# A change to a kernel

A Trainium2 kernel in raw Bass. Each change is traced through the code before it is run; then its result is given, and at the end why.

## The inputs

From the reference program:

~~~python
kernel_name = 'mk_adaln_d1_jaxref_r4_d2d41f'
~~~

The reference program's inputs, by name, type and shape:

~~~text
L0_attn_X: float32 [4, 512, 512]
L0_attn_W_in: float32 [512, 1536]
L0_attn_b_in: float32 [1536]
L0_attn_W_out: float32 [512, 512]
L0_attn_b_out: float32 [512]
L0_attn_gamma: float32 [512]
L0_attn_beta: float32 [512]
L0_ffn_W_up: float32 [512, 512]
L0_ffn_W_down: float32 [512, 512]
L0_ffn_W_gate: float32 [8, 512]
L0_ffn_W_expert: float32 [512, 512]
L0_c: float32 [4, 512]
L0_wmod: float32 [512, 3072]
~~~

## The kernel

This version passes the check below. Parts that the changes do not touch are left out, as marked.

~~~python
import concourse.bass as bass
from concourse import mybir
from contextlib import ExitStack
P = 128
B, S, D = 4, 512, 512
NT = S // P
NC = D // P
ROT = D // 4
NE = 8
NCOMP = 6
EPS = 1e-5
MIN_GATE = 0.25
IDENTITY_WEIGHT = 0.5
COL_GAMMA, COL_BETA, COL_BQ, COL_C, COL_WG = 0, NC, 2 * NC, 3 * NC, 3 * NC + NC * B
# ... lines 15 to 25 stand in the diff
SMALL_BANK = 7
def build(nc, X, cols, ident, rot, w, wmod, brow, out):
# ... lines 28 to 33 left out
    x_batch = X.rearrange("b (t p) d -> b p t d", p=P)
    out_batch = out.rearrange("b (t p) d -> b p t d", p=P)
    ROW_CA, ROW_SA, ROW_GA, ROW_GB = range(4)
    mod_rows = nc.dram_tensor("mod_rows", (4, B, D), f32, kind="Internal").ap()
    ctx = ExitStack()
    with ctx:
        def sb(name, shape, dt=f32):
            return ctx.enter_context(nc.sbuf_tensor(name, shape, dt))
        def sem(name):
            return ctx.enter_context(nc.semaphore(name))
        w_hi = sb("w_hi", [P, 4, NC, D], f32r)
        w_lo = sb("w_lo", [P, 4, NC, D], f32r)
        wg_r = sb("wg_r", [P, NC, 2 * NE], f32r)
        stage = sb("stage", [P, 2, NC * D])
        t_hi = sb("t_hi", [P, 2, NC, S], f32r)
        t_lo = sb("t_lo", [P, 2, NC, S], f32r)
        g_hi = sb("g_hi", [P, NC, S], f32r)
        g_lo = sb("g_lo", [P, NC, S], f32r)
        xs = sb("xs", [P, B * NT * D])
        hb = sb("hb", [P, 2, NT, D])
        z = sb("z", [P, NT, D])
        ca_bc = sb("ca_bc", [P, D])
        sa_bc = sb("sa_bc", [P, D])
        gate_bc = sb("gate_bc", [P, B * D])
        bkv_bc = sb("bkv_bc", [P, 2, D])
        bo_bc = sb("bo_bc", [P, D])
        rot_sb = sb("rot_sb", [P, NT, 2 * ROT])
        v_sb = sb("v_sb", [P, 2, D])
        es = v_sb
        prod = sb("prod", [P, D + 2 * ROT])
# ... lines 64 to 72 stand in the diff
        xnm = sb("xnm", [P, NT])
        fold = cross[:].rearrange("p (i r) -> p i r", i=2)
# ... lines 75 to 82 stand in the diff
        xmn = sb("xmn", [P, NT])
        xss = sb("xss", [P, NT])
        xst = sb("xst", [P, NT, 6])
        xmv = sb("xmv", [P, NT, 2])
        xve = sb("xve", [P, NT])
        xrs = sb("xrs", [P, NT])
# ... lines 89 to 97 left out
        xjunk = sb("xjunk", [P, D], mybir.dt.bfloat16)
        a_col = sb("a_col", [P, NC])
# ... lines 100 to 105 stand in the diff
        tex = sb("tex", [P, NT, 2])
        tsum = sb("tsum", [P, NT])
        trec = sb("trec", [P, NT])
        trw = sb("trw", [P, NT, 2])
        rsum = sb("rsum", [P, NT])
        ps = ctx.enter_context(nc.psum_tensor("ps", [P, 8, 512], f32))
# ... lines 112 to 117 stand in the diff
        wkv_in = [[sem(f"wkv_in{k}{i}") for i in range(2)] for k in range(NC)]
        w_in = [sem(f"w_in{i}") for i in range(7)]
        row_out = sem("row_out")
        ca_in = sem("ca_in")
        ga_in = sem("ga_in")
        gb_in = [sem(f"gb_in{b}") for b in range(B)]
        cst = sem("cst")
        c_exp = sem("c_exp")
        c_steps = sem("c_steps")
# ... lines 127 to 132 stand in the diff
        wlo_q = sem("wlo_q")
        wlo_k, wlo_v = sem("wlo_k"), sem("wlo_v")
# ... lines 135 to 141 stand in the diff
        bc_ps = sem("bc_ps")
        afold = sem("afold")
        xst_s, xmv_s, xve_s, xrs_s = (sem(n) for n in ("xst_s", "xmv_s", "xve_s", "xrs_s"))
        xnm_s = sem("xnm_s")
        xn_s = sem("xn_s")
        scaled0_s = sem("scaled0_s")
        scaled_s = sem("scaled_s")
        h1_s = sem("h1_s")
        hst_s, hmv_s, hve_s, hrs_s, hnm_s = (sem(n) for n in ("hst_s", "hmv_s", "hve_s", "hrs_s", "hnm_s"))
        z_s = sem("z_s")
        t_ps, t_full, t_his, t_los = (sem(n) for n in ("t_ps", "t_full", "t_his", "t_los"))
# ... lines 153 to 172 left out
        def wait(eng, s, v):
            if v > 0:
                eng.wait_ge(s, v)
        def tok(b, t):
            return slice((b * NT + t) * D, (b * NT + t + 1) * D)
        def x_slot(b):
            return xs[:, b * NT * D:(b + 1) * NT * D]
        def h_row_of(g, t):
            return hb[:, g % 2, t, :]
# ... lines 182 to 189 left out
            return None
        N_CONST = 3 * 16
# ... lines 192 to 229 stand in the diff
                sp.dma_start(ca_bc[:], mod_rows[ROW_CA, b:b + 1, :].to_broadcast([P, D])).then_inc(ca_in, 16)
                sp.dma_start(sa_bc[:], mod_rows[ROW_SA, b:b + 1, :].to_broadcast([P, D])).then_inc(ca_in, 16)
            def load_gate_b(b):
                sp.wait_ge(x2_dve, b * 2 + 2)
                sp.wait_ge(x2_pool, b * 2 + 2)
# ... lines 235 to 253 stand in the diff
            load_modulation(2)
            load_modulation(3)
# ... lines 256 to 258 left out
            sp.dma_start(w_raw[6], w[6]).then_inc(w_in[6], 16)
            load_gate_b(B - 1)
            for i in range((B - 1) * NT):
                sp.wait_ge(out_s, i + 1)
                sp.dma_start(out_rows[i], xs[:, i * D:(i + 1) * D]).then_inc(out_dma, 16)
            for i, (t, part, _) in enumerate(LAST_PARTS):
                sp.wait_ge(last_out, i + 1)
                sp.dma_start(out_rows[(B - 1) * NT + t][:, part], xs[:, tok(B - 1, t)][:, part]).then_inc(out_dma, 16)
            sp.wait_ge(out_dma, ((B - 1) * NT + len(LAST_PARTS)) * 16)
        @block.gpsimd
        def _(pool):
            def power(dst, src, n, s):
# ... lines 271 to 286 stand in the diff
                wait(pool, wgt_s, n - 1)
                power(rnm[:, t % 2, :], nsq[:, t % 2, :], 2, rnm_s)
                pool.wait_ge(rnm_s, n + 1)
                wait(pool, kacc, n - 1)
                nc.gpsimd.tensor_tensor(wgt[:, t % 2:t % 2 + 1], rnm[:, t % 2, 0:1], rnm[:, t % 2, 1:2],
                                        ALU.mult).then_inc(wgt_s, 1)
            def x2_out(b, t):
                pool.wait_ge(o_y, b * NT + t + 1)
                h = h_row_of(b, t)
                nc.gpsimd.tensor_tensor(h, h, gate_bc[:, b * D:(b + 1) * D], ALU.mult).then_inc(og_pool, 1)
                pool.wait_ge(og_pool, b * 2 + t - 1)
                nc.gpsimd.tensor_tensor(xs[:, tok(b, t)], xs[:, tok(b, t)], h, ALU.add).then_inc(x2_pool, 1)
            def base(g, t):
                pool.wait_ge(z_s, g * NT + t + 1)
# ... lines 301 to 307 stand in the diff
                    pool.wait_ge(ca_in, g * 32)
                nc.gpsimd.tensor_tensor(h_row_of(g, t), z[:, t, :], ca_bc[:], ALU.mult).then_inc(scaled_s, 1)
            def attention(b):
                if b == 0:
# ... lines 312 to 318 stand in the diff
                    weight(b, 1)
                    scale_rows(1, 3)
                    rstd_h(1, 0, 2)
                    weight(b, 2)
                    rstd_h(1, 2, 2)
# ... lines 324 to 343 left out
                if b == 0:
                    pool.wait_ge(const_in, N_CONST)
# ... lines 346 to 350 left out
                        base(b + 1, t)
                else:
# ... lines 353 to 361 stand in the diff
            rstd_h(B + 1, 0, NT)
            x2_out(B - 1, 2)
            x2_out(B - 1, 3)
            low_part(6, whi, (5,) * NC, wlo_down)
            for g in range(B + 2, 2 * B):
                rstd_h(g, 0, NT)
        @block.scalar
        def _(act):
            def split_hi(i):
                act.wait_ge(w_in[i], 16)
# ... lines 372 to 375 left out
                nc.scalar.activation(w_hi[:, W_ORDER[i]].rearrange("p k n -> p (k n)"), w_raw[i], ACT.Copy).then_inc(whi, 1)
            def norm_sums(b, t):
                n = b * NT + t
                wait(act, rnm_s, n - 1)
                k_rows, v_rows = ps[:, kv_pair(b, t)[0], :], v_sb[:, t % 2, :]
                for i, (src, ready) in enumerate(((k_rows, kb_s), (v_rows, kv_sb))):
                    act.wait_ge(ready, n + 1)
# ... lines 383 to 393 stand in the diff
                                         accum_out=xsum[:, t:t + 1]).then_inc(xsum_s, 1)
            def x_squares(g):
                act.wait_ge(xmn_s, g - 1)
                for t in range(NT):
                    act.wait_ge(xsum_s, (g - 2) * 2 * NT + NT + t)
                    nc.scalar.activation(xjunk[:], xs[:, tok(g, t)], ACT.Square, bias=xmn[:, t:t + 1],
# ... lines 400 to 406 stand in the diff
            def normalise(g, t0, n):
                act.wait_ge(hnm_s, g * NT + t0 + n)
                if t0 == 0:
                    wait(act, t_ps, g * NC)
                for t in range(t0, t0 + n):
                    src = h_row_of(g, t) if g < B else xs[:, tok(g - B, t)]
                    nc.scalar.activation(z[:, t, :], src, ACT.Identity, bias=hnm[:, t:t + 1],
                                         scale=hrs[:, t:t + 1]).then_inc(z_s, 1)
            def t_evac(g, c):
                n = g * NC + c
                act.wait_ge(t_ps, n + 1)
                whole = ps[:, T_BANKS[c % 2], :]
                if g >= B:
                    j = (g - B) * NC + c
                    scale, bias = cb_col[:, j:j + 1], sb_col[:, j:j + 1]
# ... lines 422 to 428 stand in the diff
                act.wait_ge(q_ps, n + 1)
                if c == 0:
                    act.wait_ge(ab_sb, b + 1)
                whole = ps[:, Q_BANKS[c], :]
                nc.scalar.activation(whole, whole, ACT.Identity,
                                     bias=ab_col[:, c:c + 1], scale=a_col[:, c:c + 1]).then_inc(q_full, 1)
                act.wait_ge(q_full, n + 1)
                nc.scalar.activation(g_hi[:, c, :], whole, ACT.Copy).then_inc(q_his, 1)
            def u_evac(b, c):
                act.wait_ge(u_ps, b * NC + c + 1)
                nc.scalar.activation(g_hi[:, c, :], ps[:, U_BANKS[c % 2], :], ACT.Relu).then_inc(u_his, 1)
            def e_evac(b, t):
# ... lines 441 to 445 left out
                else:
                    wait(act, d_y, (b * NT + t - 2) * 2 + 1)
                nc.scalar.activation(es[:, t % 2, :], ps[:, E_BANKS[t], :], ACT.Copy,
                                     scale=rsum[:, t:t + 1]).then_inc(es_s, 1)
            def attention(b):
# ... lines 451 to 454 left out
                if b == 0:
                    normalise_x(1)
                elif b + 2 < B:
                    x_sums(b + 2)
# ... lines 459 to 464 stand in the diff
                elif b < B - 1:
                    normalise(b + 1, 0, 2)
                norm_sums(b, 2)
                if b == 0:
                    normalise(1, 0, 2)
                    normalise(1, 2, 2)
                elif b < B - 1:
                    normalise(b + 1, 2, 2)
# ... lines 473 to 477 left out
                for c in range(NC):
                    t_evac(b + 1, c)
                if b + 2 < B:
                    normalise_x(b + 2)
            act.wait_ge(col_in, 16)
# ... lines 483 to 498 stand in the diff
                last = b == B - 1
                act.wait_ge(lg_ps, b + 1)
                nc.scalar.activation(lgt, ps[0:2 * NE, SMALL_BANK, :], ACT.Copy).then_inc(lg_t, 1)
# ... lines 502 to 523 left out
        def _(dve):
            v = nc.vector
            def split_lo(i):
                dve.wait_ge(whi, 4)
                r = W_ORDER[i]
                v.tensor_tensor(w_lo[:, r].rearrange("p k n -> p (k n)"), w_raw[i],
                                w_hi[:, r].rearrange("p k n -> p (k n)").bitcast(f32), ALU.subtract).then_inc(wlo, 1)
            def split_lo_out(k):
                dve.wait_ge(whi, 2)
# ... lines 533 to 539 stand in the diff
                for t in range(NT):
                    dve.wait_ge(xst_s, g * NT + t + 1)
                    v.bn_aggr(xmv[:, t, :], xst[:, t, :]).then_inc(xmv_s, 1)
                dve.wait_ge(xmv_s, g * NT + NT)
                v.tensor_scalar(xve[:], xmv[:, :, 1], EPS, None, ALU.add).then_inc(xve_s, 1)
            def x_mean(g):
                dve.wait_ge(xsum_s, (g - 2) * 2 * NT + NT)
                v.tensor_scalar(xmn[:], xsum[:], -1.0 / D, None, ALU.mult).then_inc(xmn_s, 1)
            def x_var(g):
                dve.wait_ge(xsum_s, (g - 1) * 2 * NT)
# ... lines 550 to 556 stand in the diff
                    dve.wait_ge(xmn_s, g - 1)
                    v.tensor_tensor(xnm[:], xmn[:], xrs[:], ALU.mult).then_inc(xnm_s, 1)
# ... lines 559 to 572 stand in the diff
            def x2_rows(g, t):
# ... lines 574 to 576 left out
                v.bn_stats(hst[:, t, :], xs[:, tok(g - B, t)]).then_inc(hst_s, 1)
            def h_aggr(g, t0, n):
                for t in range(t0, t0 + n):
                    dve.wait_ge(hst_s, g * NT + t + 1)
                    v.bn_aggr(hmv[:, t, :], hst[:, t, :]).then_inc(hmv_s, 1)
                dve.wait_ge(hmv_s, g * NT + t0 + n)
                v.tensor_scalar(hve[:, t0:t0 + n], hmv[:, t0:t0 + n, 1], EPS, None, ALU.add).then_inc(hve_s, n)
            def h_shift(g, t0, n):
# ... lines 585 to 590 stand in the diff
                                ALU.subtract).then_inc(t_los, 1)
            def kv_rows(b, t):
# ... lines 593 to 595 left out
                v.tensor_tensor(ps[:, k_bank, :], ps[:, k_bank, :], bkv_bc[:, 0, :], ALU.add).then_inc(kb_s, 1)
                wait(dve, nsq_s, (n - 1) * 2)
                v.tensor_tensor(v_sb[:, t % 2, :], ps[:, v_bank, :], bkv_bc[:, 1, :], ALU.add).then_inc(kv_sb, 1)
            def kv_products(b, t):
# ... lines 600 to 603 left out
                v.tensor_tensor(cross[:, 0:ROT], k[:, 0:ROT], val[:, ROT:2 * ROT], ALU.mult).then_inc(kcross, 1)
                v.tensor_tensor(cross[:, ROT:2 * ROT], k[:, ROT:2 * ROT], val[:, 0:ROT], ALU.mult).then_inc(kcross, 1)
                wait(dve, kacc, n)
                v.tensor_tensor(prod[:, 0:D], k, val, ALU.mult).then_inc(kprod, 1)
                dve.wait_ge(kcross, n * 2 + 2)
                v.tensor_tensor(prod[:, D + ROT:D + 2 * ROT], cross[:, 0:ROT], cross[:, ROT:2 * ROT],
                                ALU.add).then_inc(krot, 1)
                dve.wait_ge(kprod, n + 1)
                v.tensor_tensor(prod[:, D:D + ROT], prod[:, 0:ROT], prod[:, ROT:2 * ROT], ALU.subtract).then_inc(krot, 1)
# ... lines 613 to 643 left out
            def o_evac(b, t):
# ... lines 645 to 648 left out
                v.tensor_tensor(h, ps[:, O_BANKS[t], :], h, ALU.add).then_inc(o_y, 1)
            def x2_out(b, t):
                dve.wait_ge(o_y, b * NT + t + 1)
                h = h_row_of(b, t)
                v.tensor_tensor(h, h, gate_bc[:, b * D:(b + 1) * D], ALU.mult).then_inc(og_dve, 1)
                dve.wait_ge(og_dve, b * 2 + t + 1)
                v.tensor_tensor(xs[:, tok(b, t)], xs[:, tok(b, t)], h, ALU.add).then_inc(x2_dve, 1)
# ... lines 656 to 662 left out
            def attention(b):
# ... lines 664 to 666 left out
                        q_split(b - 1, c)
# ... lines 668 to 679 stand in the diff
                        x_mean(b + 2)
                kv_sum(b, 0)
                if 0 < b < B - 1:
                    h_row(b + 1, 0)
                    h_row(b + 1, 1)
# ... lines 685 to 692 left out
                if 0 < b < B - 1:
                    h_stats(b + 1, 0)
                    h_stats(b + 1, 1)
                    h_row(b + 1, 2)
                    h_row(b + 1, 3)
                    h_stats(b + 1, 2)
# ... lines 699 to 704 stand in the diff
                    h_stats(1, 1)
                    h_aggr(1, 0, 2)
                    x_mean(2)
                else:
                    h_shift(B, 0, NT)
# ... lines 710 to 713 left out
                if b == 0:
                    h_shift(1, 0, 2)
                    h_row(1, 2)
                    h_row(1, 3)
                    h_stats(1, 2)
                    h_stats(1, 3)
                    h_aggr(1, 2, 2)
# ... lines 721 to 726 stand in the diff
                kv_rows(b, 3)
                kv_products(b, 3)
                t_split(b + 1, 0)
                t_split(b + 1, 1)
# ... lines 731 to 733 left out
                    x_var(2)
                t_split(b + 1, 2)
                t_split(b + 1, 3)
                if b == 0:
                    x_shift(2)
                    for k in range(NC):
                        split_lo_out(k)
            v.memset(half[:, 0:1], 1.0).then_inc(cst, 1)
# ... lines 742 to 807 stand in the diff
                    dve.wait_ge(ga_in, B * 16)
            def routing(b):
                dve.wait_ge(lg_ps2, b + 1)
                v.tensor_copy(lg2[:], ps[:, SMALL_BANK, 0:NT * 2 * NE].rearrange("p (t e) -> p t e", t=NT)).then_inc(lg_s, 1)
                dve.wait_ge(lg_s, b * 2 + 1)
                v.tensor_tensor(lg[:], lg2[:, :, 0:NE], lg2[:, :, NE:2 * NE], ALU.add).then_inc(lg_s, 1)
# ... lines 814 to 817 left out
                v.tensor_tensor(tdif[:], top8[:, :, 0:2], top8[:, :, 0:1].to_broadcast([P, NT, 2]),
                                ALU.subtract).then_inc(top_s, 1)
            def routing_sum(b):
                dve.wait_ge(ex_s, b + 1)
                v.tensor_tensor(tsum[:], tex[:, :, 0], tex[:, :, 1], ALU.add).then_inc(lg_sum, 1)
# ... lines 823 to 825 left out
                v.tensor_tensor(trw[:], tex[:], trec[:].rearrange("p (t o) -> p t o", o=1).to_broadcast([P, NT, 2]),
                                ALU.mult).then_inc(lg_sum, 1)
                dve.wait_ge(lg_sum, b * 3 + 3)
                v.tensor_tensor(rsum[:], trw[:, :, 0], trw[:, :, 1], ALU.add).then_inc(rsum_s, 1)
# ... lines 830 to 840 left out
            def d_evac_last(i):
                t, part, bank = LAST_PARTS[i]
# ... lines 843 to 857 left out
            def ffn(b):
                last = b == B - 1
# ... lines 860 to 896 left out
        def _(pe):
            mm = nc.tensor.matmul
            def three(dst, l_hi, l_lo, r_hi, r_lo, start, stop):
                mm(dst, l_hi, r_hi, start=start, stop=False)
                mm(dst, l_hi, r_lo, start=False, stop=False)
                return mm(dst, l_lo, r_hi, start=False, stop=stop)
            def mod_row(bank, src, sems):
                for k in range(NC):
                    pe.wait_ge(sems[k % len(sems)], 16)
# ... lines 906 to 918 stand in the diff
                wait(pe, t_los, g * NC + c - 1)
                for t in range(NT):
                    last = nc.tensor.transpose(ps[:, T_BANKS[c % 2], t * P:(t + 1) * P], z[:, t, c * P:(c + 1) * P], idn[:])
                last.then_inc(t_ps, 1)
            def kv_tile(b, t):
# ... lines 924 to 927 left out
                if b > 0 and t == 2:
# ... lines 929 to 935 stand in the diff
                        if t == 0:
                            pe.wait_ge(split, k + 1)
                        last = three(ps[:, bank, :], hi, lo, w_hi[:, r, k, :], w_lo[:, r, k, :], k == 0, k == NC - 1)
                last.then_inc(kv_ps, 1)
            def feature_chunk(g, bank, r, c, s):
                for k in range(NC):
                    last = three(ps[:, bank, :], w_hi[:, r, k, c * P:(c + 1) * P], w_lo[:, r, k, c * P:(c + 1) * P],
                                 t_hi[:, g % 2, k, :], t_lo[:, g % 2, k, :], k == 0, k == NC - 1)
                last.then_inc(s, 1)
            def a_sums(b):
                pe.wait_ge(afold, b * 3 + 3)
                pe.wait_ge(t_los, (b + 1) * NC + 3)
# ... lines 948 to 951 left out
                mm(a[:, 3:4], acc[:, 3 * P:4 * P], half[:, 0:1], start=True, stop=True).then_inc(a_ps, 1)
            def out_rows_of(b):
                for t in range(NT):
                    for k in range(NC):
# ... lines 956 to 958 left out
                        done = three(ps[:, O_BANKS[t], :], g_hi[:, k, t * P:(t + 1) * P], g_lo[:, k, t * P:(t + 1) * P],
                                     w_hi[:, WO, k, :], w_lo[:, WO, k, :], k == 0, k == NC - 1)
                    done.then_inc(o_ps, 1)
            def attention(b):
# ... lines 963 to 973 stand in the diff
                        pe.wait_ge(kv_sb, b * NT + 3)
                        pe.wait_ge(kprod, b * NT + 3)
                    feature_chunk(b, Q_BANKS[c], WQ, c, q_ps)
# ... lines 977 to 981 left out
                        transposes(b + 1, 3)
# ... lines 983 to 1002 stand in the diff
                for k in range(NC):
                    if b == 0 and t == 0:
                        pe.wait_ge(wlo_expert, k + 1)
                    done = three(ps[:, E_BANKS[t], :], t_hi[:, b % 2, k, t * P:(t + 1) * P], t_lo[:, b % 2, k, t * P:(t + 1) * P],
                                 w_hi[:, WEXP, k, :], w_lo[:, WEXP, k, :], k == 0, k == NC - 1)
                done.then_inc(e_ps, 1)
            def ffn(b):
                last = b == B - 1
                pe.wait_ge(t_los, (b + B) * NC + NC)
# ... lines 1012 to 1060 left out
def layout(inputs):
# ... lines 1062 to 1067 left out
    w_in = a["L0_attn_W_in"].reshape(D, 3, D)[:, :, perm]
# ... lines 1069 to 1071 left out
    wmod = a["L0_wmod"].reshape(D, NCOMP, D)
# ... lines 1073 to 1099 left out
~~~

## The check

Each version is built for the chip and then run in the instruction-level simulator with its race detector on. The run must end, and the outputs must be finite and agree with the reference within bounds. A version can fail by a data race, a semaphore race, a deadlock, NaN or inf, wrong values, a read of memory that it has not written, or a refusal by the build. The simulator fills memory that was never written with NaN and refuses most reads of bytes that still belong to an earlier tile.

## Change 1, to the kernel above

~~~diff
--- before.py
+++ after.py
@@ -15,11 +15,12 @@
 COLS = COL_WG + NC * NE
 WK, WV, WQ, WO = range(4)
 WUP, WEXP, WDOWN = WK, WV, WQ
-X_PAIR, Y_PAIR = (0, 1), (2, 3)
-Q_BANKS = (4, 5, 2, 3)
-O_BANKS = (4, 5, 2, 3)
+X_PAIR, Y_PAIR = (2, 3), (0, 1)
+Q_BANKS = (4, 5, 0, 1)
+O_BANKS = (4, 5, 0, 1)
 U_BANKS = (4, 5)
-E_BANKS = (0, 1, 2, 3)
+E_BANKS = (2, 3, 0, 1)
+MOD_BANK, MODT_BANK = 4, 5
 D_BANKS = (4, 5)
 T_BANKS = (6, 7)
 SUM_BANK = 6
@@ -64,9 +65,7 @@
         cross = sb("cross", [P, 2 * ROT])
         acc = sb("acc", [P, D + 2 * ROT])
         rows = v_sb[0:B]
-        sign = gate_bc[0:B, 0:2 * D].rearrange("p (a d) -> p a d", a=2)
-        gate_rows = hb[0:B, 1, 0:2]
-        gate_abs = hb[0:B, 1, 2:4]
+        mod_raw, mod_abs, mod_sign, gate_rows = (xs[:, ((B - 1) * NT + i) * D:((B - 1) * NT + i + 1) * D] for i in range(4))
         col = sb("col", [P, COLS])
         idn = sb("idn", [P, P])
         half = sb("half", [P, 2])
@@ -75,8 +74,7 @@
         pair = sb("pair", [P, 2, ROT])
         ones = pair[0:1, 0, :]
         expo = sb("expo", [P, NT])
-        sc = sb("sc", [P, NC * B])
-        sc_t = sb("sc_t", [P, 3, NC * B])
+        sc = sb("sc", [P, NC * B + 32 - B])
         cb_col = sb("cb_col", [P, B * NC])
         sb_col = sb("sb_col", [P, B * NC])
         xsum = sb("xsum", [P, NT])
@@ -100,6 +98,7 @@
         ab_col = sb("ab_col", [P, NC])
         lgt = prod[0:2 * NE, 0:S]
         lg2 = sb("lg2", [P, NT, 2 * NE])
+        sc_t = lg2[:, 0:3, :]
         lg = sb("lg", [P, NT, NE])
         top8 = sb("top8", [P, NT, 8])
         tdif = sb("tdif", [P, NT, 2])
@@ -112,6 +111,7 @@
         col_in = sem("col_in")
         const_in = sem("const_in")
         x_in = sem("x_in")
+        x0_in = [sem(f"x0_in{i}") for i in range(2)]
         wm_in = [sem(f"wm_in{i}") for i in range(NCOMP)]
         ca_w = [sem(f"ca_w{k}") for k in range(NC)]
         sa_w = [sem(f"sa_w{k}") for k in range(NC)]
@@ -127,6 +127,10 @@
         wg_hi_s = sem("wg_hi_s")
         mod_ps = sem("mod_ps")
         mod_sb = sem("mod_sb")
+        mod_row_s = sem("mod_row_s")
+        sign_s, gate_s = sem("sign_s"), sem("gate_s")
+        modt_ps, col_sb = sem("modt_ps"), sem("col_sb")
+        t0_full = sem("t0_full")
         whi_k, whi_v = sem("whi_k"), sem("whi_v")
         whi = sem("whi")
         wlo = sem("wlo")
@@ -135,7 +139,7 @@
         wlo_out = sem("wlo_out")
         wlo_expert, wlo_down = sem("wlo_expert"), sem("wlo_down")
         ident_in = sem("ident_in")
-        g2_s = sem("g2_s")
+        abs_s = sem("abs_s")
         gate_out = sem("gate_out")
         lg_t = sem("lg_t")
         lg_ps2 = sem("lg_ps2")
@@ -192,38 +196,30 @@
         HALF = D // 2
         LAST_PARTS = [(0, slice(0, D), 4), (1, slice(0, D), 5), (2, slice(0, D), 6), (3, slice(0, HALF), 7), (3, slice(HALF, D), 4)]
         W_ORDER = (WK, WV, WQ, WO, WUP, WEXP, WDOWN)
+        MODS = ((2, x_slot(3)), (5, gate_bc[:]), (4, stage[:, 0, :]), (3, stage[:, 1, :]))
         w_raw = (stage[:, 0, :], stage[:, 1, :], x_slot(2), stage[:, 0, :], stage[:, 1, :], stage[:, 0, :], stage[:, 1, :])
         @block.sync
         def _(sp):
             sp.dma_start(col[:], cols).then_inc(col_in, 16)
             for k in range(NC):
                 sp.dma_start(x_slot(2)[:, k * D:(k + 1) * D], wmod[1][:, k * D:(k + 1) * D]).then_inc(ca_w[k], 16)
-            sp.dma_start(x_slot(0).rearrange("p (t d) -> p t d", t=NT), x_batch[0]).then_inc(x_in, 16)
+            for i in range(2):
+                sp.dma_start(x_slot(0)[:, 2 * i * D:2 * (i + 1) * D].rearrange("p (t d) -> p t d", t=2),
+                             x_batch[0][:, 2 * i:2 * i + 2, :]).then_inc(x0_in[i], 16)
             for k in range(NC):
                 sp.dma_start(x_slot(3)[:, k * D:(k + 1) * D], wmod[0][:, k * D:(k + 1) * D]).then_inc(sa_w[k], 16)
-            sp.dma_start(x_slot(1), wmod[2]).then_inc(wm_in[2], 16)
-            sp.dma_start(gate_bc[:], wmod[4]).then_inc(wm_in[4], 16)
             sp.dma_start(idn[:], ident).then_inc(ident_in, 16)
-            sp.wait_ge(mod_ps, 1)
-            sp.dma_start(x_slot(2), wmod[5]).then_inc(wm_in[5], 16)
-            sp.wait_ge(mod_ps, 2)
-            sp.dma_start(x_slot(3), wmod[3]).then_inc(wm_in[3], 16)
             for k in range(NC):
                 for i in range(2):
                     sp.dma_start(w_raw[i][:, k * D:(k + 1) * D], w[i][:, k * D:(k + 1) * D]).then_inc(wkv_in[k][i], 16)
-            sp.wait_ge(mod_ps, 5)
-            sp.dma_start(w_raw[2], w[2]).then_inc(w_in[2], 16)
             sp.wait_ge(mod_sb, 2)
             sp.dma_start(mod_rows[ROW_CA], rows[:, 0, :]).then_inc(row_out, 16)
             sp.dma_start(mod_rows[ROW_SA], rows[:, 1, :]).then_inc(row_out, 16)
-            sp.wait_ge(mod_sb, 5)
-            sp.dma_start(mod_rows[ROW_GA], gate_rows[:, 0, :]).then_inc(gate_out, 16)
-            sp.dma_start(mod_rows[ROW_GB], gate_rows[:, 1, :]).then_inc(gate_out, 16)
             sp.dma_start(bkv_bc[:].rearrange("p a d -> p (a d)"), brow[0:1, 0:2 * D].to_broadcast([P, 2 * D])).then_inc(const_in, 16)
             sp.dma_start(rot_sb[:], rot).then_inc(const_in, 16)
-            sp.dma_start(bo_bc[:], brow[0:1, 2 * D:3 * D].to_broadcast([P, D])).then_inc(const_in, 16)
             def load_x(b):
-                sp.wait_ge(x_in, b * 16)
+                if b > 1:
+                    sp.wait_ge(x_in, (b - 1) * 16)
                 sp.dma_start(x_slot(b).rearrange("p (t d) -> p t d", t=NT), x_batch[b]).then_inc(x_in, 16)
             def load_modulation(b):
                 sp.wait_ge(h1_s, b * NT)
@@ -235,19 +231,30 @@
                 sp.dma_start(gate_bc[:, b * D:(b + 1) * D],
                              mod_rows[ROW_GB, b:b + 1, :].to_broadcast([P, D])).then_inc(gb_in[b], 16)
             load_x(1)
+            sp.wait_ge(mod_ps, 2)
+            sp.dma_start(MODS[0][1], wmod[MODS[0][0]]).then_inc(wm_in[MODS[0][0]], 16)
             sp.wait_ge(row_out, 32)
             load_modulation(1)
+            sp.dma_start(MODS[1][1], wmod[MODS[1][0]]).then_inc(wm_in[MODS[1][0]], 16)
+            sp.dma_start(w_raw[2], w[2]).then_inc(w_in[2], 16)
+            sp.wait_ge(wlo_k, NC)
+            sp.dma_start(MODS[2][1], wmod[MODS[2][0]]).then_inc(wm_in[MODS[2][0]], 16)
+            sp.wait_ge(wlo_v, NC)
+            sp.dma_start(MODS[3][1], wmod[MODS[3][0]]).then_inc(wm_in[MODS[3][0]], 16)
+            sp.dma_start(bo_bc[:], brow[0:1, 2 * D:3 * D].to_broadcast([P, D])).then_inc(const_in, 16)
+            sp.wait_ge(mod_ps, 3)
+            sp.dma_start(w_raw[3], w[3]).then_inc(w_in[3], 16)
+            sp.wait_ge(gate_s, 1)
+            sp.dma_start(mod_rows[ROW_GA], gate_rows[0:B, :]).then_inc(gate_out, 16)
+            sp.dma_start(mod_rows[ROW_GB], gate_rows[32:32 + B, :]).then_inc(gate_out, 16)
             sp.wait_ge(gate_out, 32)
             for b in range(B):
                 sp.dma_start(gate_bc[:, b * D:(b + 1) * D],
                              mod_rows[ROW_GA, b:b + 1, :].to_broadcast([P, D])).then_inc(ga_in, 16)
-            sp.wait_ge(wlo_k, NC)
-            sp.dma_start(w_raw[3], w[3]).then_inc(w_in[3], 16)
             sp.wait_ge(wlo_q, NC)
             load_x(2)
-            sp.wait_ge(mod_ps, 6)
+            sp.wait_ge(modt_ps, 1)
             load_x(3)
-            sp.wait_ge(wlo_v, NC)
             sp.dma_start(w_raw[4], w[4]).then_inc(w_in[4], 16)
             sp.wait_ge(wlo_out, NC)
             sp.dma_start(w_raw[5], w[5]).then_inc(w_in[5], 16)
@@ -271,16 +278,23 @@
                 nc.gpsimd.tensor_tensor(dst, src, expo[:, 0:n], ALU.pow).then_inc(s, 1)
             def rstd_x(g):
                 pool.wait_ge(xve_s, g + 1)
+                if g == 1:
+                    pool.wait_ge(h1_s, NT)
                 power(xrs[:], xve[:], NT, xrs_s)
             def rstd_h(g, t0, n):
                 pool.wait_ge(hve_s, g * NT + t0 + n)
                 wait(pool, z_s, g * NT)
                 nc.gpsimd.tensor_tensor(hrs[:, t0:t0 + n], hve[:, t0:t0 + n], expo[:, 0:n], ALU.pow).then_inc(hrs_s, n)
+            def low_chunk(i, k, s):
+                nc.gpsimd.tensor_tensor(w_lo[:, W_ORDER[i], k, :], w_raw[i][:, k * D:(k + 1) * D],
+                                        w_hi[:, W_ORDER[i], k, :].bitcast(f32), ALU.subtract).then_inc(s, 1)
             def low_part(i, hi_ready, counts, s):
                 for k in range(NC):
                     pool.wait_ge(hi_ready, counts[k])
-                    nc.gpsimd.tensor_tensor(w_lo[:, W_ORDER[i], k, :], w_raw[i][:, k * D:(k + 1) * D],
-                                            w_hi[:, W_ORDER[i], k, :].bitcast(f32), ALU.subtract).then_inc(s, 1)
+                    low_chunk(i, k, s)
+            def low_kv(i, k):
+                pool.wait_ge(whi_v if i else whi_k, k + 1)
+                low_chunk(i, k, wlo_v if i else wlo_k)
             def weight(b, t):
                 n = b * NT + t
                 pool.wait_ge(nsq_s, n * 2 + 2)
@@ -301,7 +315,7 @@
                 h = h_row_of(g, t)
                 nc.gpsimd.tensor_tensor(h, h, bo_bc[:], ALU.add).then_inc(base_s, 1)
             def scale_rows(g, t):
-                pool.wait_ge(xn_s, g * NT + t + 1)
+                pool.wait_ge(xn_s, (g - 1) * NT + t + 1)
                 if g >= 2:
                     pool.wait_ge(x2_dve if t < 2 else x2_pool, (g - 2) * 2 + t % 2 + 1)
                 if t == 0:
@@ -312,7 +326,6 @@
                     rstd_x(1)
                 weight(b, 0)
                 if b == 0:
-                    pool.wait_ge(gate_out, 32)
                     scale_rows(1, 0)
                     scale_rows(1, 1)
                     scale_rows(1, 2)
@@ -353,9 +366,16 @@
                     low_part(5, whi, (3,) * NC, wlo_expert)
             pool.wait_ge(cst, 4)
             rstd_x(0)
-            rstd_h(0, 0, 2)
-            rstd_h(0, 2, 2)
-            low_part(0, whi_k, (1, 2, 3, 4), wlo_k)
+            low_kv(0, 0)
+            low_kv(1, 0)
+            rstd_h(0, 0, 1)
+            low_kv(0, 1)
+            rstd_h(0, 1, 1)
+            low_kv(1, 1)
+            rstd_h(0, 2, 1)
+            low_kv(0, 2)
+            rstd_h(0, 3, 1)
+            low_kv(1, 2)
             low_part(2, whi, (1,) * NC, wlo_q)
             for b in range(B):
                 attention(b)
@@ -383,11 +403,22 @@
                     wait(act, nsq_s, n * 2 + i)
                     nc.scalar.activation(sqj[:], src, ACT.Square,
                                          accum_out=nsq[:, t % 2, i:i + 1]).then_inc(nsq_s, 1)
-            def split_hi_k(k):
-                act.wait_ge(wkv_in[k][0], 16)
-                nc.scalar.activation(w_hi[:, WK, k, :], w_raw[0][:, k * D:(k + 1) * D], ACT.Copy).then_inc(whi_k, 1)
+            def split_hi_kv(i, k):
+                act.wait_ge(wkv_in[k][i], 16)
+                nc.scalar.activation(w_hi[:, W_ORDER[i], k, :], w_raw[i][:, k * D:(k + 1) * D],
+                                     ACT.Copy).then_inc(whi_v if i else whi_k, 1)
+            def t0_evac(t):
+                act.wait_ge(t_ps, t + 1)
+                bank = ps[:, T_BANKS[t % 2], :]
+                for c in range(NC):
+                    part = bank[:, c * P:(c + 1) * P]
+                    nc.scalar.activation(part, part, ACT.Identity, bias=col[:, COL_BETA + c:COL_BETA + c + 1],
+                                         scale=col[:, COL_GAMMA + c:COL_GAMMA + c + 1]).then_inc(t0_full, 1)
+                act.wait_ge(t0_full, (t + 1) * NC)
+                nc.scalar.activation(t_hi[:, 0, :, t * P:(t + 1) * P], bank.rearrange("p (c s) -> p c s", c=NC),
+                                     ACT.Copy).then_inc(t_his, 1)
             def x_sums(g):
-                act.wait_ge(x_in, g * 16 + 16)
+                act.wait_ge(x_in, g * 16)
                 for t in range(NT):
                     wait(act, xsum_s, (g - 2) * 2 * NT + t)
                     nc.scalar.activation(xjunk[:], xs[:, tok(g, t)], ACT.Identity,
@@ -400,7 +431,7 @@
                                          accum_out=xss[:, t:t + 1]).then_inc(xsum_s, 1)
             def normalise_x(g):
                 wait(act, t_ps, g * NC)
-                act.wait_ge(xnm_s, g + 1)
+                act.wait_ge(xnm_s, g)
                 for t in range(NT):
                     nc.scalar.activation(z[:, t, :], xs[:, tok(g, t)], ACT.Identity, bias=xnm[:, t:t + 1],
                                          scale=xrs[:, t:t + 1]).then_inc(xn_s, 1)
@@ -422,7 +453,7 @@
                 else:
                     scale, bias = col[:, COL_GAMMA + c:COL_GAMMA + c + 1], col[:, COL_BETA + c:COL_BETA + c + 1]
                 nc.scalar.activation(whole, whole, ACT.Identity, bias=bias, scale=scale).then_inc(t_full, 1)
-                act.wait_ge(t_full, n + 1)
+                act.wait_ge(t_full, n + 1 - NC)
                 nc.scalar.activation(t_hi[:, g % 2, c, :], whole, ACT.Copy).then_inc(t_his, 1)
             def q_evac(b, c):
                 n = b * NC + c
@@ -459,6 +490,10 @@
                     x_squares(b + 2)
                 norm_sums(b, 1)
                 if b == 0:
+                    act.wait_ge(mod_ps, 3)
+                    nc.scalar.activation(mod_abs, ps[:, MOD_BANK, :], ACT.Abs, scale=2.0).then_inc(abs_s, 1)
+                    act.wait_ge(abs_s, 1)
+                    nc.scalar.activation(mod_raw, ps[:, MOD_BANK, :], ACT.Copy).then_inc(mod_row_s, 1)
                     split_hi(3)
                     x_sums(2)
                     x_squares(2)
@@ -483,16 +518,22 @@
             nc.scalar.activation(sc_t[:, 0, :], col[:, COL_C:COL_C + NC * B], ACT.Exp, scale=-1.0).then_inc(c_exp, 1)
             nc.scalar.activation(wg_r[:, :, 0:NE], col[:, COL_WG:COLS].rearrange("p (k e) -> p k e", k=NC),
                                  ACT.Copy).then_inc(wg_hi_s, 1)
-            normalise_x(0)
-            normalise(0, 0, 2)
-            normalise(0, 2, 2)
-            act.wait_ge(mod_ps, 5)
-            nc.scalar.activation(gate_abs, ps[0:B, 4:6, :], ACT.Abs, scale=2.0).then_inc(g2_s, 1)
-            for c in range(NC):
-                split_hi_k(c)
-                t_evac(0, c)
+            act.wait_ge(mod_ps, 2)
+            nc.scalar.activation(rows[:, 1, :], ps[0:B, 1, :], ACT.Copy).then_inc(mod_sb, 1)
+            for k in range(3):
+                split_hi_kv(0, k)
+                split_hi_kv(1, k)
+            normalise(0, 0, 1)
+            t0_evac(0)
+            normalise(0, 1, 1)
+            split_hi_kv(0, 3)
+            split_hi_kv(1, 3)
+            normalise(0, 2, 1)
+            t0_evac(1)
+            normalise(0, 3, 1)
             split_hi(2)
-            act.wait_ge(mod_sb, 6)
+            t0_evac(2)
+            t0_evac(3)
             for b in range(B):
                 attention(b)
             def ffn(b):
@@ -533,7 +574,7 @@
                 v.tensor_tensor(w_lo[:, WO, k, :], w_raw[3][:, k * D:(k + 1) * D],
                                 w_hi[:, WO, k, :].bitcast(f32), ALU.subtract).then_inc(wlo_out, 1)
             def x_stats(g):
-                dve.wait_ge(x_in, g * 16 + 16)
+                dve.wait_ge(x_in, g * 16)
                 for t in range(NT):
                     v.bn_stats(xst[:, t, :], xs[:, tok(g, t)]).then_inc(xst_s, 1)
             def x_aggr(g):
@@ -550,7 +591,7 @@
                 v.tensor_scalar(xve[:], xss[:], 1.0 / D, EPS, ALU.mult, ALU.add).then_inc(xve_s, 1)
             def x_shift(g):
                 dve.wait_ge(xrs_s, g + 1)
-                wait(dve, xn_s, g * NT)
+                wait(dve, xn_s, (g - 1) * NT)
                 if g < 2:
                     v.scalar_tensor_tensor(xnm[:], xmv[:, :, 0], -1.0, xrs[:], ALU.mult, ALU.mult).then_inc(xnm_s, 1)
                 else:
@@ -559,14 +600,10 @@
             def h_row(g, t):
                 n = g * NT + t
                 h = h_row_of(g, t)
-                if g == 0:
-                    dve.wait_ge(scaled0_s, t + 1)
-                    v.tensor_tensor(h, h, ps[:, 3, :], ALU.add).then_inc(h1_s, 1)
-                else:
-                    dve.wait_ge(scaled_s, n + 1 - NT)
-                    if t == 0:
-                        dve.wait_ge(ca_in, g * 32)
-                    v.tensor_tensor(h, h, sa_bc[:], ALU.add).then_inc(h1_s, 1)
+                dve.wait_ge(scaled_s, n + 1 - NT)
+                if t == 0:
+                    dve.wait_ge(ca_in, g * 32)
+                v.tensor_tensor(h, h, sa_bc[:], ALU.add).then_inc(h1_s, 1)
             def h_stats(g, t):
                 dve.wait_ge(h1_s, g * NT + t + 1)
                 v.bn_stats(hst[:, t, :], h_row_of(g, t)).then_inc(hst_s, 1)
@@ -585,6 +622,11 @@
                 dve.wait_ge(hrs_s, g * NT + t0 + n)
                 v.scalar_tensor_tensor(hnm[:, t0:t0 + n], hmv[:, t0:t0 + n, 0], -1.0, hrs[:, t0:t0 + n],
                                        ALU.mult, ALU.mult).then_inc(hnm_s, n)
+            def t0_split(t):
+                dve.wait_ge(t_his, t + 1)
+                at = slice(t * P, (t + 1) * P)
+                v.tensor_tensor(t_lo[:, 0, :, at], ps[:, T_BANKS[t % 2], :].rearrange("p (c s) -> p c s", c=NC),
+                                t_hi[:, 0, :, at].bitcast(f32), ALU.subtract).then_inc(t_los, 1)
             def t_split(g, c):
                 dve.wait_ge(t_his, g * NC + c + 1)
                 v.tensor_tensor(t_lo[:, g % 2, c, :], ps[:, T_BANKS[c % 2], :], t_hi[:, g % 2, c, :].bitcast(f32),
@@ -668,12 +710,15 @@
                 if b == 0:
                     x_stats(1)
                     x_aggr(1)
-                    dve.wait_ge(const_in, N_CONST)
+                    dve.wait_ge(const_in, 32)
                     dve.wait_ge(row_out, 32)
                 kv_rows(b, 0)
                 if b == 0:
                     x_shift(1)
+                    t0_split(2)
                 kv_products(b, 0)
+                if b == 0:
+                    t0_split(3)
                 if b > 0:
                     finish_rows(b - 1)
                     if b + 2 < B:
@@ -699,6 +744,7 @@
                     h_stats(b + 1, 3)
                     h_aggr(b + 1, 0, NT)
                 elif b == 0:
+                    mod_gates()
                     h_row(1, 0)
                     h_row(1, 1)
                     h_stats(1, 0)
@@ -721,6 +767,7 @@
                 kv_products(b, 2)
                 if b == 0:
                     h_shift(1, 2, 2)
+                    mod_cols()
                 if b + 2 < B and b > 0:
                     x_shift(b + 2)
                 kv_sum(b, 2)
@@ -742,66 +789,67 @@
             v.memset(half[:, 1:2], 0.5).then_inc(cst, 1)
             v.memset(ones, 1.0).then_inc(cst, 1)
             v.memset(expo[:], -0.5).then_inc(cst, 1)
+            v.memset(sc[:, NC * B:], 0.0).then_inc(cst, 1)
             dve.wait_ge(c_exp, 1)
             v.tensor_scalar(sc_t[:, 1, :], sc_t[:, 0, :], 1.0, None, ALU.add).then_inc(c_steps, 1)
             dve.wait_ge(c_steps, 1)
             v.reciprocal(sc_t[:, 2, :], sc_t[:, 1, :]).then_inc(c_steps, 1)
             dve.wait_ge(c_steps, 2)
-            v.tensor_tensor(sc[:], sc_t[:, 2, :], col[:, COL_C:COL_C + NC * B], ALU.mult).then_inc(c_steps, 1)
+            v.tensor_tensor(sc[:, 0:NC * B], sc_t[:, 2, :], col[:, COL_C:COL_C + NC * B], ALU.mult).then_inc(c_steps, 1)
             dve.wait_ge(wg_hi_s, 1)
             v.tensor_tensor(wg_r[:, :, NE:2 * NE], col[:, COL_WG:COLS].rearrange("p (k e) -> p k e", k=NC),
                             wg_r[:, :, 0:NE].bitcast(f32), ALU.subtract).then_inc(c_steps, 1)
-            x_stats(0)
-            x_aggr(0)
             dve.wait_ge(mod_ps, 1)
             v.tensor_scalar(rows[:, 0, :], ps[0:B, 0, :], 1.0, None, ALU.add).then_inc(mod_sb, 1)
-            x_shift(0)
-            dve.wait_ge(mod_ps, 2)
-            v.tensor_copy(rows[:, 1, :], ps[0:B, 1, :]).then_inc(mod_sb, 1)
-            def scale_row0(t):
-                dve.wait_ge(bc_ps, 1)
-                dve.wait_ge(xn_s, t + 1)
-                v.tensor_tensor(h_row_of(0, t), z[:, t, :], ps[:, 2, :], ALU.mult).then_inc(scaled0_s, 1)
-            scale_row0(0)
-            scale_row0(1)
-            dve.wait_ge(bc_ps, 2)
-            h_row(0, 0)
-            h_row(0, 1)
-            h_stats(0, 0)
-            h_stats(0, 1)
-            h_aggr(0, 0, 2)
-            scale_row0(2)
-            scale_row0(3)
-            h_shift(0, 0, 2)
-            h_row(0, 2)
-            h_row(0, 3)
-            h_stats(0, 2)
-            h_stats(0, 3)
-            h_aggr(0, 2, 2)
-            dve.wait_ge(mod_ps, 4)
-            v.tensor_scalar(cb_col[:].rearrange("p (b c) -> p c b", c=NC),
-                            ps[:, 0, 0:NC * B].rearrange("p (c b) -> p c b", c=NC), 1.0, None, ALU.add).then_inc(mod_sb, 1)
-            h_shift(0, 2, 2)
-            def split_v(k):
-                raw, hi = w_raw[1][:, k * D:(k + 1) * D], w_hi[:, WV, k, :]
-                dve.wait_ge(wkv_in[k][1], 16)
-                v.tensor_copy(hi, raw).then_inc(whi_v, 1)
-                dve.wait_ge(whi_v, k + 1)
-                v.tensor_tensor(w_lo[:, WV, k, :], raw, hi.bitcast(f32), ALU.subtract).then_inc(wlo_v, 1)
-            split_v(0)
-            dve.wait_ge(g2_s, 1)
-            v.tensor_scalar(sign, ps[0:B, 4:6, :], 0.0, 0.5, ALU.is_ge, ALU.subtract).then_inc(mod_sb, 1)
-            dve.wait_ge(mod_sb, 4)
-            v.scalar_tensor_tensor(gate_rows, gate_abs, 2 * MIN_GATE, sign, ALU.max, ALU.mult).then_inc(mod_sb, 1)
-            t_split(0, 0)
-            split_v(1)
-            dve.wait_ge(mod_ps, 6)
-            v.tensor_copy(sb_col[:].rearrange("p (b c) -> p c b", c=NC),
-                          ps[:, 1, 0:NC * B].rearrange("p (c b) -> p c b", c=NC)).then_inc(mod_sb, 1)
-            t_split(0, 1)
-            for c in range(2, NC):
-                split_v(c)
-                t_split(0, c)
+            for t in range(NT):
+                if t % 2 == 0:
+                    dve.wait_ge(x0_in[t // 2], 16)
+                v.bn_stats(xst[:, t, :], xs[:, tok(0, t)]).then_inc(xst_s, 1)
+            x_aggr(0)
+            dve.wait_ge(bc_ps, 1)
+            for t in range(NT):
+                v.scalar_tensor_tensor(h_row_of(0, t), xs[:, tok(0, t)], xmv[:, t, 0:1], ps[:, 2, :],
+                                       ALU.subtract, ALU.mult).then_inc(scaled0_s, 1)
+            def h_row0(t):
+                if t == 0:
+                    dve.wait_ge(xrs_s, 1)
+                    dve.wait_ge(bc_ps, 2)
+                dve.wait_ge(scaled0_s, t + 1)
+                h = h_row_of(0, t)
+                v.scalar_tensor_tensor(h, h, xrs[:, t:t + 1], ps[:, 3, :], ALU.mult, ALU.add).then_inc(h1_s, 1)
+                h_stats(0, t)
+            def split_lo_kv(i, k):
+                dve.wait_ge(whi_v if i else whi_k, k + 1)
+                dve.wait_ge(wlo_v if i else wlo_k, k)
+                v.tensor_tensor(w_lo[:, W_ORDER[i], k, :], w_raw[i][:, k * D:(k + 1) * D],
+                                w_hi[:, W_ORDER[i], k, :].bitcast(f32), ALU.subtract).then_inc(wlo_v if i else wlo_k, 1)
+            def mod_gates():
+                dve.wait_ge(mod_row_s, 1)
+                v.tensor_scalar(mod_sign, ps[:, MOD_BANK, :], 0.0, 0.5, ALU.is_ge, ALU.subtract).then_inc(sign_s, 1)
+                dve.wait_ge(sign_s, 1)
+                v.scalar_tensor_tensor(gate_rows, mod_abs, 2 * MIN_GATE, mod_sign, ALU.max, ALU.mult).then_inc(gate_s, 1)
+            def mod_cols():
+                dve.wait_ge(modt_ps, 1)
+                turned = ps[:, MODT_BANK, :].rearrange("p (c j b) -> p j b c", c=NC, j=4)
+                v.tensor_scalar(cb_col[:].rearrange("p (b c) -> p b c", c=NC), turned[:, 2, 0:B, :], 1.0, None,
+                                ALU.add).then_inc(col_sb, 1)
+                v.tensor_copy(sb_col[:].rearrange("p (b c) -> p b c", c=NC), turned[:, 3, 0:B, :]).then_inc(col_sb, 1)
+            h_row0(0)
+            h_aggr(0, 0, 1)
+            h_row0(1)
+            h_aggr(0, 1, 1)
+            h_shift(0, 0, 1)
+            h_row0(2)
+            h_aggr(0, 2, 1)
+            h_shift(0, 1, 1)
+            h_row0(3)
+            h_aggr(0, 3, 1)
+            h_shift(0, 2, 1)
+            t0_split(0)
+            h_shift(0, 3, 1)
+            split_lo_kv(0, 3)
+            split_lo_kv(1, 3)
+            t0_split(1)
             for b in range(B):
                 attention(b)
                 if b == 0:
@@ -906,13 +954,26 @@
                     last = mm(ps[0:B, bank, :], sc[:, k * B:(k + 1) * B], src[:, k * D:(k + 1) * D],
                               start=(k == 0), stop=(k == NC - 1))
                 last.then_inc(mod_ps, 1)
-            def mod_col(bank, src, s):
-                pe.wait_ge(s, 16)
+            def mod_rest():
+                for _, s in zip(range(4), MODS):
+                    pe.wait_ge(wm_in[s[0]], 16)
+                for k in range(NC):
+                    for j in range(4):
+                        last = mm(ps[32 * j:32 * j + 32, MOD_BANK, :], sc[:, k * B:k * B + 32],
+                                  MODS[j][1][:, k * D:(k + 1) * D], start=(k == 0), stop=(k == NC - 1),
+                                  tile_position=(0, 32 * j))
+                last.then_inc(mod_ps, 1)
+            def mod_turn():
+                pe.wait_ge(mod_row_s, 1)
                 for c in range(NC):
-                    for k in range(NC):
-                        last = mm(ps[:, bank, c * B:(c + 1) * B], src[:, k * D + c * P:k * D + (c + 1) * P],
-                                  sc[:, k * B:(k + 1) * B], start=(k == 0), stop=(k == NC - 1))
-                last.then_inc(mod_ps, 1)
+                    last = nc.tensor.transpose(ps[:, MODT_BANK, c * P:(c + 1) * P], mod_raw[:, c * P:(c + 1) * P], idn[:])
+                last.then_inc(modt_ps, 1)
+            def transposes0(t):
+                pe.wait_ge(z_s, t + 1)
+                wait(pe, t_los, t - 1)
+                for c in range(NC):
+                    last = nc.tensor.transpose(ps[:, T_BANKS[t % 2], c * P:(c + 1) * P], z[:, t, c * P:(c + 1) * P], idn[:])
+                last.then_inc(t_ps, 1)
             def transposes(g, c):
                 if c == 0:
                     pe.wait_ge(z_s, g * NT + NT)
@@ -929,7 +990,9 @@
                     pe.wait_ge(o_y, (b - 1) * NT + NT)
                 banks = kv_pair(b, t)
                 for k in range(NC):
-                    if t == 0:
+                    if b == 0 and k == 0:
+                        pe.wait_ge(t_los, t + 1)
+                    if b > 0 and t == 0:
                         pe.wait_ge(t_los, b * NC + k + 1)
                     lo, hi = t_lo[:, b % 2, k, t * P:(t + 1) * P], t_hi[:, b % 2, k, t * P:(t + 1) * P]
                     for bank, r, split in zip(banks, (WK, WV), (wlo_k, wlo_v)):
@@ -963,11 +1026,23 @@
                 kv_tile(b, 0)
                 if b > 0:
                     out_rows_of(b - 1)
+                else:
+                    transposes0(2)
+                    transposes0(3)
                 for t in range(1, NT):
+                    if b == 0 and t == 1:
+                        pe.wait_ge(h1_s, NT)
                     kv_tile(b, t)
+                    if b == 0 and t == 1:
+                        mod_rest()
+                    if b == 0 and t == 2:
+                        mod_turn()
                 for c in range(NC):
                     if b == 0 and c == 0:
                         pe.wait_ge(wlo_q, NC)
+                        pe.wait_ge(sign_s, 1)
+                    if b == 0 and c == 1:
+                        pe.wait_ge(col_sb, 2)
                     if c < 2:
                         wait(pe, o_y, (b - 1) * NT + c + 1)
                     else:
@@ -983,20 +1058,16 @@
                 a_sums(b)
             pe.wait_ge(c_steps, 3)
             mod_row(0, x_slot(2), ca_w)
-            mod_row(1, x_slot(3), sa_w)
-            for i in range(2):
+            def broadcast0(i):
                 pe.wait_ge(mod_sb, i + 1)
                 mm(ps[:, 2 + i, :], ones, rows[0:1, i, :], start=True, stop=True).then_inc(bc_ps, 1)
-            mod_row(4, x_slot(1), wm_in[2:3])
-            mod_col(0, gate_bc[:], wm_in[4])
-            mod_row(5, x_slot(2), wm_in[5:6])
+            broadcast0(0)
+            mod_row(1, x_slot(3), sa_w)
+            broadcast0(1)
             pe.wait_ge(ident_in, 16)
-            transposes(0, 0)
-            transposes(0, 1)
-            mod_col(1, x_slot(3), wm_in[3])
-            transposes(0, 2)
-            transposes(0, 3)
-            pe.wait_ge(mod_sb, 6)
+            transposes0(0)
+            transposes0(1)
+            pe.wait_ge(mod_sb, 2)
             for b in range(B):
                 attention(b)
             def expert_rows(b, t):
~~~

### Trace

1. Hunks in order.
- Constants: K/V pairs swap banks; Q/O banks become (4,5,0,1), E banks (2,3,0,1); new `MOD_BANK` 4, `MODT_BANK` 5.
- `mod_raw, mod_abs, mod_sign, gate_rows` become token slots 12..15 of `xs`, that is `x_slot(3)`.
- `sc` widens to 44 columns; `sc_t` aliases `lg2[:, 0:3, :]`.
- New semaphores `x0_in`, `mod_row_s`, `sign_s`, `gate_s`, `modt_ps`, `col_sb`, `t0_full`, `abs_s`.
- `MODS`: wmod 2, 5, 4, 3 go to `x_slot(3)`, `gate_bc`, `stage[:, 0]`, `stage[:, 1]`.
- Sync: batch 0 loads in halves; `x_in` counts from batch 1; loads of `MODS`, `w[2]`, `bo_bc`, `w[3]`, gate rows move.
- Pool: `rstd_x(1)` waits `h1_s`; `low_kv`; `xn_s` offset; `gate_out` wait removed; new prologue.
- Act: `split_hi_kv`, `t0_evac`, offsets of `x_in`, `xnm_s`, `t_full`; Abs and Copy of bank 4; new prologue.
- DVE: offsets; `t0_split`; `const_in` wait 32; `mod_gates`, `mod_cols`; new prologue; memset of `sc[:, 16:]`.
- PE: `mod_rest`, `mod_turn`, `transposes0`; new waits; new prologue order.

2. `const_in` wait. Three DMAs increment it by 16: `bkv_bc`, `rot_sb`, and now, much later, `bo_bc`. DVE waits `dve.wait_ge(const_in, 32)`; Pool waits for `N_CONST` = 48. Can 32 be reached by `bo_bc` in place of one of the first two? `bo_bc` is issued after `sp.wait_ge(wlo_v, NC)`. That count comes from `split_lo_kv(1, 3)`, whose chain runs through `whi_v`, `wkv_in` and DVE prologue work. Nothing in the chain waits on `const_in`.

3. What sync waits on between `rot_sb` and `bo_bc`: `mod_ps` 2, `row_out` 32, `h1_s` 4 (in `load_modulation(1)`), `wlo_k` 4, `wlo_v` 4. `load_x(1)` no longer waits. None of these follows the DVE wait on `const_in`, which lies in `attention(0)` after the whole prologue, after `x_stats(1)` and `x_aggr(1)`. So all three DMAs may be in flight together when DVE tests for 32. The Trainium skill, "DMA: Bandwidth & Descriptors", states that completion is not FIFO per issuing engine, and that a wait on a semaphore shared by DMAs in flight can be met by a later DMA's increments. The value 32 can therefore be made of `bkv_bc` + `bo_bc`, or `rot_sb` + `bo_bc`. This is a wait that different increments can meet, and `kv_rows(0, 0)` reads `bkv_bc` directly behind it. The passing code waited for 48, which was unambiguous.

4. When is it met? `bo_bc` issues once `wlo_v` reaches 4. DVE then runs `t0_split(1)`, `x_stats(1)`, `x_aggr(1)` and the wait. The DMA and the wait sit close together with no order between them. The ambiguity comes from the program structure and holds on every schedule. It falls at the start of `attention(0)`, so earlier faults need a check.

5. `mod_sb` now has two producers: DVE (`rows[:, 0, :]`, after `mod_ps` 1) and Act (`rows[:, 1, :]`, after `mod_ps` 2). Can `broadcast0(0)`'s wait for 1 be met by Act? `mod_ps` 2 comes from `mod_row(1, ...)`, which PE issues after that wait has passed. The order is forced. Sync's wait for 2 needs both.

6. `cst` now has five increments, with Pool waiting for 4. All five are DVE memsets in queue order, so 4 means through `expo`. The fifth, the memset of `sc[:, NC * B:]`, is never waited on directly. `mod_rest` reads `sc[:, 12:44]` at k=3. DVE's later increments such as `c_steps` 3 and `h1_s` 4 are waited on by PE, and the skill describes the VectorE queue as strict FIFO, so this likely closes. PE's read of `ones` in `broadcast0(0)` relies on the same chain through `mod_sb` 1.

7. `wlo_k`/`wlo_v`: Pool gives counts 1..3; DVE gives 4 after `dve.wait_ge(wlo_k, 3)`. Ordered. `whi_k`, `whi_v` come from Act alone, four each.

8. Banks 2/3 in the prologue: the broadcasts are read by DVE through `h_row0(3)`. `kv_pair` is left out; with `pe.wait_ge(h1_s, NT)` at t=1, tile 0 plausibly uses (0,1) and tile 1 (2,3). Banks 0/1 were evacuated at `mod_sb` 2, which PE waits on. `xmv[:, t, 0:1]` is read after `dve.wait_ge(xmv_s, 4)` in `x_aggr(0)`.

9. `transposes0`/`t0_evac`/`t0_split`: t=0,1 use banks 6,7; t=2 waits `t_los` 1, t=3 waits `t_los` 2. `t_ps`, `t_his`, `t_los` each reach 4 for batch 0, matching later offsets `g * NC`. `t_full` starts at g=1: n=4 waits 1. Output layout is feature chunk c per 128 columns, tokens of tile t, which matches `t_hi[:, 0, :, tP:(t+1)P]`. Deadlock check: `t0_split(2)` sits after `kv_rows(0,0)` and `x_shift(1)`. `x_shift(1)` needs Pool `rstd_x(1)`, after `low_part(2, ...)`, which needs `split_hi(2)`, placed before `t0_evac(2)` on Act. `w[2]` loads after `h1_s` 4. No cycle appears.

10. `w[2]` into `x_slot(2)`: `mod_ps` 2 was waited before. `MODS[0]` into `x_slot(3)` follows the same wait. `stage` reloads follow `wlo_k` 4 and `wlo_v` 4; `w[3]` follows `mod_ps` 3, `w[4]` likewise.

11. Bank 4: PE writes four quadrants, each group with its own `start`; the skill's PSUM page treats groups in different quadrants as independent. Act reads it twice, then DVE after `mod_row_s` 1; PE overwrites after `sign_s` 1. Bank 5 is written after `mod_row_s`, read after `modt_ps`, and overwritten after `col_sb` 2. `mod_raw`/`mod_abs` overwrite `x_slot(3)` after `mod_ps` 3. `load_x(3)` follows `gate_out` 32 and `modt_ps` 1.

12. Removed `pool.wait_ge(gate_out, 32)`: it guarded `hb[:, 1]`, which no longer holds gate rows. `gate_bc` is reloaded after `mod_ps` 3. `x_stats(1)` rewrites `xst` after `x_aggr(0)`. `x_aggr(1)` rewrites `xve` after DVE waited `xrs_s` 1. `rstd_x(1)` rewrites `xrs` after `h1_s` 4.

13. `x_in`: `load_x(2)` waits 16 and `load_x(3)` waits 32, so counts are serial. `xnm_s` and `xn_s` start at g=1, and the offsets agree. The old `act.wait_ge(mod_sb, 6)` that covered `cb_col` is gone. Act's read in `t_evac(B, c)` is ordered through PE's `col_sb` 2 wait and `t_ps`.

14. Weighing. The value and deadlock checks close on printed lines; the bank check rests on `kv_pair`, which is left out. The one open fault is `dve.wait_ge(const_in, 32)`, with a third unordered DMA on the same semaphore (steps 2 to 4). It is expected to be reported as an ambiguous semaphore wait, or else as a race on `bkv_bc` or `rot_sb`. Smaller risks are the unwaited `sc` memset and a build refusal of the tiled matmul. The forecast is a semaphore race at the start of `attention(0)`.

Verdict before the run: it fails with a semaphore race (chance of passing: 22 in 100).

### Result

The version passed the check. It also gave the right result on a Trainium2 chip.

## Why change 1 passed

A near version failed with a semaphore race:

~~~text
SemaphoreRace: DVE (I-1023) waits for semaphore $103 x0_in >= 16, which can be met by SP (I-57) (incremented it to 16) and also by SP (I-58) (incremented it to 32): on hardware the wait may pass after either.
~~~

From that version to this one:

~~~diff
--- before.py
+++ after.py
@@ -112,5 +112,5 @@
         const_in = sem("const_in")
         x_in = sem("x_in")
-        x0_in = sem("x0_in")
+        x0_in = [sem(f"x0_in{i}") for i in range(2)]
         wm_in = [sem(f"wm_in{i}") for i in range(NCOMP)]
         ca_w = [sem(f"ca_w{k}") for k in range(NC)]
@@ -206,5 +206,5 @@
             for i in range(2):
                 sp.dma_start(x_slot(0)[:, 2 * i * D:2 * (i + 1) * D].rearrange("p (t d) -> p t d", t=2),
-                             x_batch[0][:, 2 * i:2 * i + 2, :]).then_inc(x0_in, 16)
+                             x_batch[0][:, 2 * i:2 * i + 2, :]).then_inc(x0_in[i], 16)
             for k in range(NC):
                 sp.dma_start(x_slot(3)[:, k * D:(k + 1) * D], wmod[0][:, k * D:(k + 1) * D]).then_inc(sa_w[k], 16)
@@ -327,5 +327,4 @@
                 weight(b, 0)
                 if b == 0:
-                    pool.wait_ge(gate_out, 32)
                     scale_rows(1, 0)
                     scale_rows(1, 1)
@@ -769,4 +768,5 @@
                 if b == 0:
                     h_shift(1, 2, 2)
+                    mod_cols()
                 if b + 2 < B and b > 0:
                     x_shift(b + 2)
@@ -783,5 +783,4 @@
                 t_split(b + 1, 3)
                 if b == 0:
-                    mod_cols()
                     x_shift(2)
                     for k in range(NC):
@@ -805,5 +804,5 @@
             for t in range(NT):
                 if t % 2 == 0:
-                    dve.wait_ge(x0_in, 16 + t * 8)
+                    dve.wait_ge(x0_in[t // 2], 16)
                 v.bn_stats(xst[:, t, :], xs[:, tok(0, t)]).then_inc(xst_s, 1)
             x_aggr(0)
~~~

The closest place to a break is the split load of batch 0. Both halves are issued from sync with no wait between them. In the near version both did `then_inc(x0_in, 16)`, and `16 + t * 8` gave 16 at t=0. The message names this wait: `x0_in >= 16` (I-1023) can be met by I-57 or I-58, likely the two halves. The rule comes from the message and agrees with the Trainium skill, "DMA: Bandwidth & Descriptors": DMAs in flight together that are waited on separately need a semaphore each, unless the later increment is ordered after the wait or after the increments that the wait counts, or the waiting engine's earlier waits already show that the counted ones have landed. `x0_in[i]` with `dve.wait_ge(x0_in[t // 2], 16)` gives each wait one producer. The other lines that differ, the removed `pool.wait_ge(gate_out, 32)` and the earlier `mod_cols()`, do not touch `x0_in`, and the message does not name them.

`dve.wait_ge(const_in, 32)` looks similar, since `bo_bc` adds a third 16. `x_stats(1)` precedes it and waits `x_in` 16. Only `load_x(1)` can supply that count, because `load_x(2)` waits for 16 before it issues. `load_x(1)` follows the `bkv_bc` and `rot_sb` loads on sync and spans 128 partitions, so it uses all 16 DMA engines. The same page states that each engine consumes descriptors in ring order and that its increment lands after its earlier writes. By that page's account of the increment, both constants have then landed, whatever `bo_bc` does. Ring order alone does not put a later write after an earlier one, so whether the checker accepts the wait for this reason is open; no message says so, and a version without the `x_in` wait is not run.

The trace in hindsight. Steps 3 and 4 went wrong. Step 3 concluded "The value 32 can therefore be made of `bkv_bc` + `bo_bc`, or `rot_sb` + `bo_bc`", and step 4 added that this "holds on every schedule". Step 3 listed what sync waits on before issuing `bo_bc`, and step 4 listed what DVE runs before the wait. Both assumed that DVE knows nothing of the first two loads on reaching the wait, and both named `x_stats(1)` without opening it. Its first line, `dve.wait_ge(x_in, g * 16)`, waits for `load_x(1)`, a 128-partition load issued after both constants on the same queue. The cited page limits its "not FIFO" warning with the example of a later DMA on fewer engines, and it gives the per-engine ordering of the increment in the same passage. Step 14 carried the error on: it called this wait "the one open fault" and built the wrong forecast on it.

No step tested `x0_in`, the place where the near version failed; it appears only in step 1. The counts in steps 5, 7, 9 and 13 recount correctly.

To carry over. When a change lowers a wait on a semaphore shared by several DMAs, check the waiting engine's earlier waits as well as the issuer's: an increment that the wait does not count is safe when it is ordered after the wait or after the increments that the wait counts, and the order of the DMAs in one queue does not give that by itself. When a load is split into parts that are waited on separately with no such order, and the waiting engine's earlier waits do not already show that the counted parts have landed, check that each part has its own semaphore.
